# Limiting how many indirect row gathers the GpSimd queue keeps in flight in a graph-attention kernel

A Trainium2 kernel in raw Bass, reviewed for correctness before it was run.

## The reference

~~~python
import numpy as np
import jax
import jax.numpy as jnp
def _softmax(x, axis=-1):
    return jax.nn.softmax(x, axis=axis)
def _gelu(x):
    return jax.nn.gelu(x, approximate=True)
def _silu(x):
    return jax.nn.silu(x)
def _sigmoid(x):
    return jax.nn.sigmoid(x)
def _layernorm(x, axis=-1, eps=1e-5):
    m = jnp.mean(x, axis=axis, keepdims=True)
    v = jnp.var(x, axis=axis, keepdims=True)
    return (x - m) / jnp.sqrt(v + eps)
def _scatter_add(tgt, idx, src, axis=0):
    return tgt.at[idx].add(src)
def _segment_sum(src, seg, n):
    return jax.ops.segment_sum(src, seg, n)
kernel_name = 'mk_adj_preln_d1_adj_256_b18c82'
def setup_inputs(seed: int = 0):
    np.random.seed(seed)
    _w = jnp.asarray
    def _rec_inputs():
        import jax
        import jax.numpy as jnp
        _gk = jax.random.key(seed)
        x = -0.000929 + 1 * jax.random.normal(jax.random.fold_in(_gk, 1), (8192, 256), jnp.float32)
        _w = (1.0 + jnp.arange(8192, dtype=jnp.float32)) ** -0.5
        _w = _w / _w.mean()
        _pij = jnp.clip(0.00195312 * _w[:, None] * _w[None, :], 0.0, 1.0)
        _a = jax.random.uniform(jax.random.fold_in(_gk, 2), (8192, 8192)) < _pij
        _a = jnp.logical_or(_a, jnp.eye(8192, dtype=bool))
        _af = _a.astype(jnp.float32)
        _af = _af * jax.random.uniform(jax.random.fold_in(_gk, 3), (8192, 8192), jnp.float32, 0.05, 1)
        adj = _af
        return x, adj
    x, adj = _rec_inputs()
    def _L0_gnn_setup():
        import jax, jax.numpy as jnp
        import numpy as np
        N = 4096
        IN = 256
        H = 8
        D = 32
        ALPHA = 0.2
        key = jax.random.key(seed)
        ks = jax.random.split(key, 9)
        xav = lambda k, sh: jax.random.normal(k, sh, jnp.float32) * np.float32(np.sqrt(2.0 / (sh[0] + sh[-1])))
        return {'x': jax.random.normal(ks[0], (N, IN), jnp.float32), 'adj_matrix': jax.random.uniform(ks[1], (N, N), jnp.float32), 'W': xav(ks[2], (H * D, IN)), 'We': xav(ks[3], (H, 1)), 'be': jnp.zeros((H,), jnp.float32), 'a_src': xav(ks[4], (H, D)), 'a_dst': xav(ks[5], (H, D)), 'Wr': xav(ks[6], (H * D, IN)), 'br': jnp.zeros((H * D,), jnp.float32)}
    _L0_gnn_all = _L0_gnn_setup()
    _L0_gnn_in = {k: v for k, v in _L0_gnn_all.items() if k in ('W', 'We', 'be', 'a_src', 'a_dst', 'Wr', 'br', )}
    del _L0_gnn_all
    return {
        "x": x,
        "adj": adj,
        "L0_gnn_W": _L0_gnn_in["W"],
        "L0_gnn_We": _L0_gnn_in["We"],
        "L0_gnn_be": _L0_gnn_in["be"],
        "L0_gnn_a_src": _L0_gnn_in["a_src"],
        "L0_gnn_a_dst": _L0_gnn_in["a_dst"],
        "L0_gnn_Wr": _L0_gnn_in["Wr"],
        "L0_gnn_br": _L0_gnn_in["br"],
    }
def reference(x, adj, L0_gnn_W, L0_gnn_We, L0_gnn_be, L0_gnn_a_src, L0_gnn_a_dst, L0_gnn_Wr, L0_gnn_br):
    import jax
    import jax.numpy as jnp
    def _L0_gnn_ref(x, adj_matrix, W, We, be, a_src, a_dst, Wr, br):
        import jax, jax.numpy as jnp
        import numpy as np
        N = 4096
        IN = 256
        H = 8
        D = 32
        ALPHA = 0.2
        n = x.shape[0]
        h = (x @ W.T).reshape(n, H, D)
        s_src = jnp.einsum('nhd,hd->nh', h, a_src)
        s_dst = jnp.einsum('nhd,hd->nh', h, a_dst)
        attn = s_src[:, None, :] + s_dst[None, :, :]
        attn = attn + adj_matrix[:, :, None] * We[:, 0] + be
        mask = (adj_matrix > 0)[:, :, None]
        attn = jnp.where(mask, attn, -jnp.inf)
        attn = jax.nn.leaky_relu(attn, ALPHA)
        attn = jax.nn.softmax(attn, axis=1)
        h_out = jnp.einsum('ijh,jhd->ihd', attn, h).reshape(n, H * D)
        return h_out + x @ Wr.T + br
    h = jnp.maximum(_layernorm(x, axis=-1), 0.0)
    x = x + _L0_gnn_ref(h, adj, L0_gnn_W, L0_gnn_We, L0_gnn_be, L0_gnn_a_src, L0_gnn_a_dst, L0_gnn_Wr, L0_gnn_br)
    return x
_drawn_inputs = setup_inputs
def setup_inputs(seed=0):
    import zlib
    import numpy as np
    out = dict(_drawn_inputs(seed))
    spreads = {'L0_gnn_be': (0.0, 2.0), 'L0_gnn_br': (0.0, 0.1)}
    factors = {'L0_gnn_We': 2.95, 'L0_gnn_a_src': 2.996}
    for name, (base, spread) in spreads.items():
        noise = np.random.default_rng([zlib.crc32(name.encode()), seed]).standard_normal(out[name].shape)
        drawn = base * np.exp(spread * noise) if base else spread * noise
        out[name] = jnp.asarray(drawn.astype(out[name].dtype))
    for name, factor in factors.items():
        out[name] = (out[name] * factor).astype(out[name].dtype)
    return out
~~~

## The kernel before

This version passed the check below.

Parts that the change does not touch are left out, as marked.

~~~python
from contextlib import ExitStack
import numpy as np
import concourse.bass as bass
from concourse import mybir
ALU = mybir.AluOpType
ACT = mybir.ActivationFunctionType
F32 = mybir.dt.float32
U32 = mybir.dt.uint32
I32 = mybir.dt.int32
AX_X = mybir.AxisListType.X
P = 128
N = 8192
IN = 256
H = 8
D = 32
HD = H * D
TILES = N // P
UNITS = TILES // 2
ROW = HD + H
ALPHA = 0.2
EPS = 1e-5
NEG = -1e30
PAD = 64
JBITS = 17
LOW = (1 << JBITS) - 1
GSLOTS = 94
PIECES = 8
PIECE = N // PIECES
FIRST = 1
PHASES = [(1, 2, 75, 45, 2.2), (2, 3, 61, 30, 1.8), (3, 4, 58, 22, 1.8), (4, 5, 50, 22, 1.8), (5, 6, 44, 22, 1.8),
          (6, 7, 42, 22, 1.8), (7, 8, 40, 22, 1.8), (8, 14, 36, 18, 1.6), (14, 20, 29, 14, 1.8),
          (20, 32, 25, 14, 1.8), (32, 54, 23, 9, 1.8), (54, 60, 22, 9, 1.8), (60, 64, 18, 9, 1.8)]
PHASES = [(t, t + 1, K, segs, power) for t0, t1, K, segs, power in PHASES for t in range(t0, t1)]
KMAX = 8 * (max(p[2] for p in PHASES) // 8 + 1)
VMAX = 8 * max(p[3] for p in PHASES)
DVE_PRE_END = 20
GROUP = 8
HALF = N // 2
class Phase:
    def __init__(self, spec, landed):
        self.t0, self.t1, self.K, self.segs, self.power = spec
        self.n = self.t1 - self.t0
        self.c0 = self.t0 - FIRST
        self.rounds = self.K // 8 + 1
        self.act_slots = 10 if self.K < 20 or self.K > 38 else 14 if self.K < 32 else 16
        self.dve_pre = self.t0 < DVE_PRE_END
        self.parts = 2 if self.K < 30 else 3 if self.K < 40 else 8
        self.landed = landed
        self.loop = self.n > 1
    def dve_parts(self):
        n = self.K - self.act_slots
        cuts = [n * i // self.parts for i in range(self.parts + 1)]
        return list(zip(cuts[:-1], cuts[1:]))
    def slots(self, b, lo, hi):
        if self.loop:
            return [(lo, self.half[b] + lo, hi - lo)]
        at, n = (self.start + lo) % GSLOTS, hi - lo
        first = min(n, GSLOTS - at)
        return [(lo, at, first)] + ([(lo + first, 0, n - first)] if n > first else [])
    def slot(self, b, k):
        return self.slots(b, k, k + 1)[0][1]
def plan():
    landed, phases, at, owner, half = [0, 0], [], 0, [None] * GSLOTS, None
    part_sums = 0
    for spec in PHASES:
        ph = Phase(spec, list(landed))
        assert ph.n == 1 or ph.n >= 4 and ph.n % 2 == 0
        ph.parts_before = sum(q.n * q.parts for q in phases)
        ph.act_before = sum(q.n * q.act_slots for q in phases)
        if ph.loop:
            if half is None:
                first = ph.c0 % 2
                half = [0, GSLOTS // 2] if first == 0 else [GSLOTS // 2, 0]
                for c in (ph.c0, ph.c0 + 1):
                    assert all(o is None or o[2] < c for o in owner[half[c % 2]:half[c % 2] + GSLOTS // 2 - (c == ph.c0)])
            assert ph.K <= GSLOTS // 2
            ph.half = half
        else:
            assert half is None
            ph.start = at
            ph.free_at = [owner[ph.slot(0, k)] for k in range(ph.K)]
            for n, (lo, hi) in enumerate(ph.dve_parts()):
                for k in range(lo, hi):
                    owner[ph.slot(0, k)] = ("part_sum", part_sums + n + 1, ph.c0 + 1)
            for k in range(ph.K - ph.act_slots, ph.K):
                owner[ph.slot(0, k)] = ("tile_sum", ph.c0 + 1, ph.c0 + 1)
            part_sums += ph.parts
            at = (at + ph.K) % GSLOTS
        for c in range(ph.c0, ph.c0 + ph.n):
            landed[c % 2] += 16 * ph.K
        phases.append(ph)
    return phases
def segments(n, power):
    bounds = [0]
    for s in range(1, n + 1):
        bounds.append(max(bounds[-1] + 8, int(round(N * (s / n) ** power))))
    return bounds
def gat_kernel(nc, x, adj, W, We, be, a_src, a_dst, Wr, br, out):
    table = nc.dram_tensor("table", (N + PAD, ROW), F32, kind="Internal").ap()
    resid = nc.dram_tensor("resid", (N, HD), F32, kind="Internal").ap()
    dst_rows = nc.dram_tensor("dst_rows", (H, N), F32, kind="Internal").ap()
    with ExitStack() as ctx:
        phases = plan()
        def sb(name, shape, dt=F32):
            return ctx.enter_context(nc.sbuf_tensor(name, shape, dt))
        def sem(name):
            return ctx.enter_context(nc.semaphore(name))
        banks = ctx.enter_context(nc.psum_tensor("banks", [P, 8, 512], F32))
        ps_hnT = banks[:, 0:2, :].rearrange("p u (b n) -> p u b n", b=2)
        ps_hd = banks[:, 2:6, 0:ROW + H].rearrange("p (u b) n -> p u b n", u=2)
        ps_dst = banks[:, 2:6, 384:512].rearrange("p (u b) n -> p u b n", u=2)
        ps_res = banks[:, 6:8, :].rearrange("p u (b n) -> p u b n", b=2)
        ps_w, ps_w2 = banks[:, 6, :], banks[:, 7, :]
        ps_sum = banks[:, 0:2, 0:HD]
        ps_pt = [banks[:, q, :] for q in (2, 3, 6, 7)]
        ps_acc = banks[0:D, 4:6, 0:P]
        ps_out = banks[:, 4:6, 256:256 + D]
        ps_flag, ps_flag_row = banks[:, 6, :], banks[:, 7, :]
        ident = sb("ident", [P, P])
        ones = sb("ones", [P, P])
        w_all = sb("w_all", [P, 2, 528])
        eps = sb("eps", [P, 1])
        br_all = sb("br_all", [P, HD])
        be_all = sb("be_all", [P, H])
        we_all = sb("we_all", [P, H])
        seg_base = {(n, w): sb(f"seg_base{n}", [P, n * 8]) for n, w in sorted({(ph.segs, ph.power) for ph in phases})}
        s_all = sb("s_all", [P, TILES, H])
        flags = sb("flags", [P, TILES])
        flagT = sb("flagT", [TILES, 1])
        flag_row = sb("flag_row", [1, TILES], I32)
        group_row = sb("group_row", [1, TILES // GROUP], I32)
        adj_sb = sb("adj_sb", [P, 2, N])
        gath = sb("gath", [P, GSLOTS, ROW])
        work = sb("work", [P, max(5 * VMAX + 4 * KMAX, 2 * TILES * D)])
        val8, idx8, jpad, key_lo, key_hi = (work[:, i * VMAX:(i + 1) * VMAX] for i in range(5))
        idx8, jpad, key_lo, key_hi = (w.bitcast(U32) for w in (idx8, jpad, key_lo, key_hi))
        slot_lo, slot_hi, jcol, far = (work[:, 5 * VMAX + i * KMAX:5 * VMAX + (i + 1) * KMAX] for i in range(4))
        slot_lo, slot_hi, jcol = (w.bitcast(U32) for w in (slot_lo, slot_hi, jcol))
        offs = sb("offs", [P, 2, KMAX], U32)
        aval = sb("aval", [P, 2, KMAX], U32)
        ahi = sb("ahi", [P, KMAX], U32)
        off_mask = sb("off_mask", [P, 2, KMAX])
        pre = sb("pre", [P, 2, KMAX * H])
        prob = sb("prob", [P, KMAX * H])
        flag8 = sb("flag8", [P, 1])
        rmax = sb("rmax", [P, H])
        rsum = sb("rsum", [P, H])
        rinv = sb("rinv", [P, H])
        res_sb = sb("res_sb", [P, 2, HD])
        out_sb = sb("out_sb", [P, 2, HD])
        gflat = gath[:, :, :].rearrange("p k r -> p (k r)")
        at = [0]
        def part(width):
            at[0] += width
            return gflat[:, at[0] - width:at[0]]
        w_sb = part(2 * IN).rearrange("p (q n) -> p q n", q=2)
        wr_sb = part(2 * IN).rearrange("p (q n) -> p q n", q=2)
        a_blk = part(32).rearrange("p (q n) -> p q n", q=2)
        x_sb = part(4 * 2 * IN).rearrange("p (u b n) -> p u b n", u=4, b=2)
        hn = part(2 * 2 * IN).rearrange("p (u b n) -> p u b n", u=2, b=2)
        hnT = part(2 * 2 * IN).rearrange("p (u b n) -> p u b n", u=2, b=2)
        hd_sb = part(2 * 2 * (ROW + H)).rearrange("p (u b n) -> p u b n", u=2, b=2)
        rt_sb = part(2 * 2 * HD).rearrange("p (u b n) -> p u b n", u=2, b=2)
        dst_sb = part(2 * 2 * P).rearrange("p (u b n) -> p u b n", u=2, b=2)
# ... lines 165 to 185 left out
        S = {n: sem(n) for n in (
# ... lines 187 to 189 left out
            "hd_out0", "hd_out1", "res_out0", "res_out1", "dst_out0", "dst_out1", "gath_zero", "pad_out", "base_set",
            "adj_in0", "adj_in1", "maxed", "scanned", "jadd", "jshift", "keyed", "masked_keys", "sorted_",
            "dec1", "dec2", "decoded", "az1", "az2", "pre_done", "flag_a", "flag_b",
            "gath_in0", "gath_in1", "z1", "z2", "z3", "z_ready", "exped", "summed_p", "recip", "normed",
            "weighted", "part_sum", "tile_sum", "out_copied", "out_st0", "out_st1", "res_in0", "res_in1",
            "fl_t", "fl_max", "fl_row", "fl_ready", "gr_ready", "act_weighted", "flag_init",
            "d_adj", "d_free", "d_mask", "d_ot", "d_oT", "d_dst0", "d_dst1", "d_w", "d_h0", "d_h1", "d_acc", "d_u1", "d_m1", "d_m2", "d_m", "d_leak", "d_own", "d_src", "d_exp",
            "d_tr", "d_ev", "d_used", "d_pv", "d_sum", "d_rec", "d_fin", "d_res", "d_out")}
        def hold(eng, semaphore, value):
            eng.wait_ge(semaphore, value)
            eng.sem_inc(S["held"], 1)
        def flagged_tiles(eng, body):
            with eng.Fori(0, TILES // GROUP) as gr:
                some = eng.value_load(group_row[0:1, bass.ds(gr, 1)], min_val=0, max_val=1)
                with eng.If(some > 0):
                    with eng.Fori(0, GROUP) as r:
                        t = gr * GROUP + r
                        flag = eng.value_load(flag_row[0:1, bass.ds(t, 1)], min_val=0, max_val=1)
                        with eng.If(flag > 0):
                            body(eng, t)
        def prepare(eng, e, ph, c, t, b):
            K = ph.K
            pv = pre[:, b, 0:K * H].rearrange("p (k h) -> p k h", h=H)
            e.tensor_tensor(pv, aval[:, b, 0:K].bitcast(F32).unsqueeze(2).to_broadcast([P, K, H]),
                            we_all[:, :].unsqueeze(1).to_broadcast([P, K, H]), ALU.mult).then_inc(S["az1"], 1)
            eng.wait_ge(S["az1"], c + 1)
            e.tensor_tensor(pv, pv, s_all[:, bass.ds(t, 1), :].to_broadcast([P, K, H]), ALU.add
                            ).then_inc(S["az2"], 1)
            eng.wait_ge(S["az2"], c + 1)
            e.tensor_tensor(pv, pv, off_mask[:, b, 0:K].unsqueeze(2).to_broadcast([P, K, H]), ALU.add
                            ).then_inc(S["pre_done"], 1)
        load_adj = lambda t: adj[bass.ts(t, P), :]
        by_unit = lambda a, u: a[bass.ts(u, 2 * P), :].rearrange("(b p) n -> p b n", p=P)
        block = ctx.enter_context(nc.Block())
        @block.sync
        def _(sp):
            sp.dma_start(w_sb, W.rearrange("(q p) n -> p q n", p=P)).then_inc(S["w_in"], 16)
            sp.dma_start(wr_sb, Wr.rearrange("(q p) n -> p q n", p=P)).then_inc(S["w_in"], 16)
            sp.dma_start(br_all[:, :], br.partition_broadcast(P)).then_inc(S["small_in"], 16)
            sp.dma_start(be_all[:, :], be.partition_broadcast(P)).then_inc(S["small_in"], 16)
            sp.dma_start(we_all[:, :], We.rearrange("h a -> (h a)").partition_broadcast(P)).then_inc(S["small_in"], 16)
            sp.wait_ge(S["blk_zero"], 1)
            for q in range(2):
                for r in range(4):
                    h = 4 * q + r
                    for o, a in ((0, a_dst), (H, a_src)):
                        sp.dma_start(a_blk[D * r:D * r + D, q, o + h:o + h + 1],
                                     a[h, :].rearrange("(d a) -> d a", a=1)).then_inc(S["blk_in"], 16)
            with sp.Fori(0, UNITS // 4) as i:
                for q in range(4):
                    u = 4 * i + q
                    sp.wait_ge(S["x_free"], u + 1)
                    sp.dma_start(x_sb[:, q, :, :], by_unit(x, u)).then_inc(S[f"x_in{q}"], 16)
            for ph in phases:
                def load(j):
                    t, c = j + ph.t0, j + ph.c0
                    b = (ph.c0 + (j if isinstance(j, int) else parity)) % 2
                    if not isinstance(c, int) or c >= 2:
                        sp.wait_ge(S["scanned"], c - 1)
                    for n in range(PIECES):
                        cols = slice(n * PIECE, (n + 1) * PIECE)
                        sp.dma_start(adj_sb[:, b, cols], load_adj(t)[:, cols]).then_inc(S[f"adj_in{b}"], 16)
                if not ph.loop:
                    load(0)
                else:
                    with sp.Fori(0, ph.n // 2) as i:
                        for parity in range(2):
                            load(2 * i + parity)
            sp.sem_inc(S["d_free"], 1)
            sp.sem_inc(S["d_u1"], 2)
            done = sp.alloc_register("dense_sp")
            sp.reg_mov(done, 0)
            sp.wait_ge(S["gr_ready"], 1)
            def dense_tile(sp, t):
                    n = sp.snap(done)
                    sp.wait_ge(S["d_free"], n + 1)
                    sp.dma_start(a_t, load_adj(t)).then_inc(S["d_adj"], 16)
                    sp.dma_start(dres[:, :], resid[bass.ts(t, P), :]).then_inc(S["d_res"], 16)
                    with sp.Fori(0, H // 2) as hp:
                        for b in range(2):
                            g = n * H + hp * 2 + b
                            h = hp * 2 + b
                            for r in range(2):
                                sp.wait_ge(S["d_u1"], g * 2 + (r + 1))
                                sp.dma_start(dst_bc[:, r * HALF:(r + 1) * HALF],
                                             dst_rows[bass.ds(h, 1), r * HALF:(r + 1) * HALF].partition_broadcast(P)[:, 0, :]
                                             ).then_inc(S[f"d_dst{r}"], 16)
                            sp.wait_ge(S["d_pv"], g + 1)
                            sp.dma_start(h_sb[b][:, :].rearrange("p (c d) -> p c d", d=D),
                                         table[PAD:, :].rearrange("(c p) r -> p c r", p=P)[:, :, bass.ts(h, D)]
                                         ).then_inc(S[f"d_h{b}"], 16)
                    sp.reg_add(done, done, 1)
            flagged_tiles(sp, dense_tile)
        @block.gpsimd
        def _(pool):
            pool.memset(ones[:, :], 1.0).then_inc(S["ones_set"], 1)
            pool.memset(eps[:, :], EPS).then_inc(S["eps_set"], 1)
            pool.memset(a_blk, 0.0).then_inc(S["blk_zero"], 1)
            pool.memset(flags[:, :], 1.0).then_inc(S["flag_init"], 1)
            for (n, power), base in seg_base.items():
                bounds = segments(n, power)
                for s in range(n):
                    last = pool.memset(base[:, 8 * s:8 * s + 8], float(bounds[s] + PAD))
            last.then_inc(S["base_set"], 1)
            pool.wait_ge(S["ones_set"], 1)
            pool.affine_select(out=ident[:, :], in_=ones[:, :], compare_op=ALU.is_equal, fill=0.0,
                               base=0, pattern=[[-1, P]], channel_multiplier=1).then_inc(S["ident_set"], 1)
            pool.wait_ge(S["small_in"], 48)
            with pool.Fori(0, UNITS // 2) as i:
                for q in range(2):
                    u = 2 * i + q
                    pool.wait_ge(S["hd_copied"], u + 1)
                    pool.dma_start(by_unit(table[PAD:, :], u), hd_sb[:, q, :, 0:ROW]).then_inc(S[f"hd_out{q}"], 16)
                    pool.wait_ge(S["dst_copied"], u + 1)
                    pool.dma_start(dst_rows[:, bass.ts(u, 2 * P)].rearrange("h (b p) -> h b p", b=2),
                                   dst_sb[0:H, q, :, :]).then_inc(S[f"dst_out{q}"], 16)
                    pool.wait_ge(S["res_done"], u + 1)
                    nc.gpsimd.tensor_tensor(rt_sb[:, q, :, :], rt_sb[:, q, :, :],
                                            br_all[:, :].unsqueeze(1).to_broadcast([P, 2, HD]), ALU.add
                                            ).then_inc(S["br_added"], 1)
                    pool.wait_ge(S["br_added"], u + 1)
                    pool.dma_start(by_unit(resid, u), rt_sb[:, q, :, :]).then_inc(S[f"res_out{q}"], 16)
            for b in range(2):
                for q in ("hd_out", "dst_out", "res_out"):
                    pool.wait_ge(S[f"{q}{b}"], 16 * (UNITS // 2))
            pool.memset(gflat, 0.0).then_inc(S["gath_zero"], 1)
            pool.wait_ge(S["gath_zero"], 1)
            pool.dma_start(table[0:PAD, :], gath[0:PAD, 0, :]).then_inc(S["pad_out"], 16)
            pool.wait_ge(S["pad_out"], 16)
            def gather(ph, j, b):
                c, t, K = j + ph.c0, j + ph.t0, ph.K
                pool.wait_ge(S["decoded"], c + 1)
                if not ph.dve_pre:
                    prepare(pool, nc.gpsimd, ph, c, t, b)
                waited = {"part_sum": 0, "tile_sum": 0}
                if ph.loop:
                    hold(pool, S["tile_sum"], c - 1)
                for k in range(K):
                    if not ph.loop and ph.free_at[k]:
                        summed, value, _ = ph.free_at[k]
                        if value > waited[summed]:
                            waited[summed] = value
                            pool.wait_ge(S[summed], value)
                    pool.indirect_dma_start(
                        gath[:, ph.slot(b, k), :], None, table[:, :],
                        bass.IndirectOffsetOnAxis(ap=offs[:, b, k:k + 1], axis=0),
                        bounds_check=N + PAD - 1, oob_is_err=False).then_inc(S[f"gath_in{b}"], 16)
            for ph in phases:
                if not ph.loop:
                    gather(ph, 0, ph.c0 % 2)
                else:
                    with pool.Fori(0, ph.n // 2) as i:
                        for q in range(2):
                            gather(ph, 2 * i + q, (ph.c0 + q) % 2)
            done = pool.alloc_register("dense_pool")
            pool.reg_mov(done, 0)
            pool.wait_ge(S["gr_ready"], 1)
            def dense_tile(pool, t):
                    n = pool.snap(done)
                    hold(pool, S["d_mask"], n + 1)
                    with pool.Fori(0, H) as h:
                        for r in range(2):
                            pool.wait_ge(S[f"d_dst{r}"], n * (16 * H) + (h * 16 + 16))
                            half = slice(r * HALF, (r + 1) * HALF)
                            nc.gpsimd.tensor_tensor(dst_bc[:, half], dst_bc[:, half], bias_m[:, half], ALU.add
                                                    ).then_inc(S["d_w"], 1)
                    pool.reg_add(done, done, 1)
            flagged_tiles(pool, dense_tile)
        @block.vector
        def _(dve):
            v = nc.vector
            for c in range(2):
                dve.wait_ge(S["wt_done"], c + 1)
                v.tensor_copy(w_all[:, c, 0:HD], ps_w[:, 0:HD])
                v.tensor_copy(w_all[:, c, 272:528], ps_w[:, HD:2 * HD])
                v.tensor_copy(w_all[:, c, HD:HD + 16], ps_w2[:, 0:16]).then_inc(S["wt_copied"], 1)
            dve.sem_inc(S["x_free"], 4)
            dve.wait_ge(S["small_in"], 48)
            def normalize(u, q):
                i = u // 4 if isinstance(u, int) else u >> 2
                dve.wait_ge(S[f"x_in{q}"], 16 * i + 16)
                for b in range(2):
                    last = v.bn_stats(stat[:, q, b, :], x_sb[:, q, b, :])
                last.then_inc(S["bn_done"], 1)
                hold(dve, S["bn_done"], u + 1)
                for b in range(2):
                    last = v.bn_aggr(mv[:, q, b, :], stat[:, q, b, :])
                last.then_inc(S["mv_done"], 1)
                dve.wait_ge(S["sd_done"], u + 1)
                v.reciprocal(rstd[:, q, :], sdev[:, q, :]).then_inc(S["rstd_done"], 1)
                dve.wait_ge(S["rstd_done"], u + 1)
                if not isinstance(u, int) or u >= 2:
                    dve.wait_ge(S["hnT_ps"], u - 1)
                for b in range(2):
                    last = v.tensor_scalar(hn[:, q % 2, b, :], x_sb[:, q, b, :], mv[:, q, b, 0:1],
                                           rstd[:, q, b:b + 1], ALU.subtract, ALU.mult)
                last.then_inc(S["hn_done"], 1)
            def add_biases(u, q):
                dve.wait_ge(S["hd_copied"], u + 1)
                v.tensor_tensor(s_all[:, bass.ts(u, 2), :], hd_sb[:, q % 2, :, ROW:ROW + H],
                                be_all[:, :].unsqueeze(1).to_broadcast([P, 2, H]), ALU.add).then_inc(S["s_done"], 1)
                if not isinstance(u, int):
                    dve.wait_ge(S[f"res_out{q % 2}"], (u >> 1) * 16)
                elif u >= 2:
                    dve.wait_ge(S[f"res_out{q % 2}"], u // 2 * 16)
                v.tensor_tensor(rt_sb[:, q % 2, :, :], ps_res[:, q % 2, :, :], x_sb[:, q, :, :], ALU.add
                                ).then_inc(S["res_done"], 1)
                hold(dve, S["res_done"], u + 1)
                dve.sem_inc(S["x_free"], 1)
            for u in range(4):
                normalize(u, u % 4)
                if u >= 2:
                    add_biases(u - 2, (u - 2) % 4)
            with dve.Fori(1, UNITS // 4) as i:
                for q in range(4):
                    normalize(4 * i + q, q)
                    add_biases(4 * i + (q - 2), (q - 2) % 4)
            for u in range(UNITS - 2, UNITS):
                add_biases(u, u % 4)
            dve.wait_ge(S["base_set"], 1)
            dve.wait_ge(S["flag_init"], 1)
            dve.wait_ge(S["s_done"], UNITS)
            sorted_before, r = [], 0
            for ph in phases:
                sorted_before.append(r)
                r += ph.n * 2 * ph.rounds
            def halved(c):
                return c // 2 if isinstance(c, int) else c >> 1
            def find(p, j, b):
                ph = phases[p]
                c = j + ph.c0
                VN = 8 * ph.segs
                bounds = segments(ph.segs, ph.power)
                hold(dve, S[f"adj_in{b}"], (halved(c) + 1) * 16 * PIECES)
                a = adj_sb[:, b, :]
                for s in range(ph.segs):
                    last = v.max(val8[:, 8 * s:8 * s + 8], a[:, bounds[s]:bounds[s + 1]])
                last.then_inc(S["maxed"], 1)
                hold(dve, S["maxed"], c + 1)
                for s in range(ph.segs):
                    last = v.max_index(idx8[:, 8 * s:8 * s + 8], val8[:, 8 * s:8 * s + 8],
                                       a[:, bounds[s]:bounds[s + 1]])
                last.then_inc(S["scanned"], 1)
                v.tensor_reduce(flag8[:, :], val8[:, 0:VN].rearrange("p (s e) -> p s e", e=8)[:, :, 7],
                                AX_X, ALU.max).then_inc(S["flag_a"], 1)
                dve.wait_ge(S["scanned"], c + 1)
                v.tensor_tensor(jpad[:, 0:VN], idx8[:, 0:VN], seg_base[ph.segs, ph.power][:, :], ALU.add).then_inc(S["jadd"], 1)
                dve.wait_ge(S["jadd"], c + 1)
                v.scalar_tensor_tensor(out=jpad[:, 0:VN], in0=val8[:, 0:VN], scalar=0.0, in1=jpad[:, 0:VN],
                                       op0=ALU.is_gt, op1=ALU.mult).then_inc(S["masked_keys"], 1)
                dve.wait_ge(S["masked_keys"], c + 1)
                v.tensor_scalar(idx8[:, 0:VN], jpad[:, 0:VN], JBITS, None, ALU.logical_shift_left
                                ).then_inc(S["jshift"], 1)
                dve.wait_ge(S["jshift"], c + 1)
                vb = val8[:, 0:VN].bitcast(U32)
                v.scalar_tensor_tensor(out=key_lo[:, 0:VN], in0=vb, scalar=LOW, in1=idx8[:, 0:VN],
                                       op0=ALU.bitwise_and, op1=ALU.bitwise_or)
                v.scalar_tensor_tensor(out=key_hi[:, 0:VN], in0=vb, scalar=JBITS, in1=idx8[:, 0:VN],
                                       op0=ALU.logical_shift_right, op1=ALU.bitwise_or).then_inc(S["keyed"], 1)
                hold(dve, S["keyed"], c + 1)
            def sort_step(p, j, m):
                ph = phases[p]
                K, R, VN, q = ph.K, ph.rounds, 8 * ph.segs, m // 2
                kl, kh = key_lo[:, 0:VN].bitcast(F32), key_hi[:, 0:VN].bitcast(F32)
                sl, sh = slot_lo[:, 8 * q:8 * q + 8].bitcast(F32), slot_hi[:, 8 * q:8 * q + 8].bitcast(F32)
                if m:
                    hold(dve, S["sorted_"], j * (2 * R) + (sorted_before[p] + m))
                if m % 2 == 0:
                    v.max(sl, kl)
                    v.max(sh, kh).then_inc(S["sorted_"], 1)
                elif q < R - 1:
                    v.match_replace(kl, sl, kl, 0.0)
                    v.match_replace(kh, sh, kh, 0.0).then_inc(S["sorted_"], 1)
                else:
                    v.tensor_scalar(jcol[:, 0:K], slot_lo[:, 0:K], JBITS, None, ALU.logical_shift_right
                                    ).then_inc(S["sorted_"], 1)
            def decode(p, j, b):
                ph = phases[p]
                c, t, K = j + ph.c0, j + ph.t0, ph.K
                hold(dve, S["sorted_"], j * (2 * ph.rounds) + (sorted_before[p] + 2 * ph.rounds))
                v.tensor_scalar(far[:, 0:K], jcol[:, 0:K], 1.0, float(2 * N), ALU.is_lt, ALU.mult)
# ... lines 471 to 485 left out
            def softmax_step(p, j, b, m):
                ph = phases[p]
                c, K = j + ph.c0, ph.K
                z, pr = pre[:, b, 0:K * H], prob[:, 0:K * H]
                zv, prv = (w.rearrange("p (k h) -> p k h", h=H) for w in (z, pr))
                zh, prh = (w.rearrange("p (k h) -> p h k", h=H) for w in (z, pr))
                if m == 0:
                    if isinstance(j, int):
                        turn = (j - (b - ph.c0) % 2) // 2
                    else:
                        turn = j >> 1
                    dve.wait_ge(S[f"gath_in{b}"], turn * (16 * K) + (ph.landed[b] + 16 * K))
                    dve.wait_ge(S["pre_done"], c + 1)
                    for k, at, n in ph.slots(b, 0, K):
# ... lines 500 to 522 left out
            def weight(p, j, b):
                ph = phases[p]
                c = j + ph.c0
                dve.wait_ge(S["normed"], c + 1)
                for lo, hi in ph.dve_parts():
# ... lines 528 to 531 left out
                    last.then_inc(S["weighted"], 1)
            par = lambda ph, q: (ph.c0 + q) % 2
            order = [(p, j) for p, ph in enumerate(phases) for j in range(ph.n)]
            def step(p, j, b, pn, jn):
                steps = 0 if pn is None else 2 * phases[pn].rounds
                if pn is not None:
                    find(pn, jn, b)
# ... lines 539 to 545 left out
            for c in range(2):
                p, j = order[c]
                find(p, j, c)
                for m in range(2 * phases[p].rounds):
                    sort_step(p, j, m)
                decode(p, j, c)
            for p, ph in enumerate(phases):
                if ph.loop:
                    with dve.Fori(0, ph.n // 2 - 1) as i:
                        for q in range(2):
                            step(p, 2 * i + q, par(ph, q), p, 2 * i + (q + 2))
                for j in range(ph.n - 2 if ph.loop else 0, ph.n):
                    c = ph.c0 + j
                    step(p, j, c % 2, *(order[c + 2] if c + 2 < len(order) else (None, None)))
            dve.wait_ge(S["fl_t"], 1)
            v.tensor_reduce(flagT[:, :], ps_flag[0:TILES, 0:P], AX_X, ALU.max).then_inc(S["fl_max"], 1)
# ... lines 562 to 569 left out
            def dense_tile(dve, t):
# ... lines 571 to 574 left out
                    def scores(g, h, b):
# ... lines 576 to 583 left out
                        for r in range(2):
                            hold(dve, S["d_src"] if r else S["d_own"], g + 1)
                            hold(dve, S["d_w"], g * 2 + (r + 1))
                            v.tensor_tensor_reduce(u[r], u[r], dst_bc[:, r * HALF:(r + 1) * HALF], 1.0, -3e38,
# ... lines 588 to 612 left out
                    G = n * H
# ... lines 614 to 626 left out
        def _(act):
# ... lines 628 to 635 left out
            def copies(u, q):
                act.wait_ge(S["proj_done"], u + 1)
                if not isinstance(u, int) or u >= 2:
                    half = u // 2 if isinstance(u, int) else u >> 1
                    act.wait_ge(S[f"hd_out{q % 2}"], half * 16)
                    act.wait_ge(S[f"dst_out{q % 2}"], half * 16)
# ... lines 642 to 665 left out
            def exps(p, j, b):
                ph = phases[p]
                c, K = j + ph.c0, ph.K
                act.wait_ge(S["z_ready"], c + 1)
                s.activation(prob[:, 0:K * H], pre[:, b, 0:K * H], ACT.Exp).then_inc(S["exped"], 1)
# ... lines 671 to 676 left out
            def store(p, j, b):
                ph = phases[p]
                c, t = j + ph.c0, j + ph.t0
                act.wait_ge(S["tile_sum"], c + 1)
                if not isinstance(c, int):
# ... lines 682 to 684 left out
                s.activation(out_sb[:, b, :], ps_sum[:, b, :], ACT.Copy).then_inc(S["out_copied"], 1)
                if not isinstance(t, int) or t + 2 < TILES:
                    load_res(t + 2, b)
                act.wait_ge(S["out_copied"], c + 1)
                act.dma_start(out[bass.ts(t, P), :], out_sb[:, b, :]).then_inc(S[f"out_st{b}"], 16)
            load_res(FIRST, 0)
            load_res(FIRST + 1, 1)
            par = lambda ph, q: (ph.c0 + q) % 2
            exps(0, 0, 0)
            for p, ph in enumerate(phases):
                if ph.loop:
                    with act.Fori(0, ph.n // 2 - 1) as i:
# ... lines 697 to 700 left out
                    store(p, ph.n - 2, par(ph, 0))
                if p + 1 < len(phases):
                    exps(p + 1, 0, par(phases[p + 1], 0))
                store(p, ph.n - 1, par(ph, ph.n - 1))
            for b in range(2):
# ... lines 706 to 709 left out
            def dense_tile(act, t):
# ... lines 711 to 738 left out
                    G = n * H
# ... lines 740 to 754 left out
        def _(pe):
# ... lines 756 to 777 left out
            def maps(u, q):
                pe.wait_ge(S["hnT_done"], u + 1)
                if not isinstance(u, int) or u >= 2:
                    pe.wait_ge(S["dst_copied"], u - 1)
                    pe.wait_ge(S["res_done"], u - 1)
# ... lines 783 to 803 left out
            def tile_sums(ph, j, b):
                c, K = j + ph.c0, ph.K
                pe.wait_ge(S[f"res_in{b}"], (c // 2 if isinstance(c, int) else c >> 1) * 16 + 16)
                if not isinstance(c, int) or c >= 2:
                    pe.wait_ge(S["out_copied"], c - 1)
                m.matmul(ps_sum[:, b, :], ident[:, :], res_sb[:, b, :], start=True, stop=False)
# ... lines 810 to 821 left out
                last.then_inc(S["tile_sum"], 1)
            for ph in phases:
                if not ph.loop:
                    tile_sums(ph, 0, ph.c0 % 2)
                else:
                    with pe.Fori(0, ph.n // 2) as i:
                        for q in range(2):
                            tile_sums(ph, 2 * i + q, (ph.c0 + q) % 2)
            pe.wait_ge(S["flag_b"], TILES - FIRST)
            m.transpose(ps_flag[0:TILES, 0:P], flags[:, :], ident[:, :]).then_inc(S["fl_t"], 1)
# ... lines 832 to 839 left out
            def dense_tile(pe, t):
                    n = pe.snap(done)
                    def turn_back(g, b):
                        hold(pe, S["d_ot"], g + 1)
                        m.transpose(ps_out[:, b, :], ot_sb[:, b, :], ident[0:D, 0:D]).then_inc(S["d_oT"], 1)
                    def head(h, b, landed, first=False):
                        g = n * H + h
                        pe.wait_ge(S[f"d_h{b}"], n * (16 * H // 2) + landed)
                        hv = h_sb[b][:, :].rearrange("p (c d) -> p c d", d=D)
                        def weighted(q):
# ... lines 850 to 879 left out
_INS = ["x", "adj", "L0_gnn_W", "L0_gnn_We", "L0_gnn_be", "L0_gnn_a_src", "L0_gnn_a_dst", "L0_gnn_Wr", "L0_gnn_br"]
_OUTS = [((N, HD), "float32")]
def kernel(**inputs):
# ... lines 883 to 888 left out
    for name in _INS:
        a = _np.ascontiguousarray(inputs[name])
        arrays[f"in_{name}_dram"] = a
        args.append(nc.dram_tensor(f"in_{name}_dram", a.shape, _mybir.dt.from_np(a.dtype), kind="ExternalInput").ap())
    for i, (shape, dtype) in enumerate(_OUTS):
        dt = _mybir.dt.from_np(_np.dtype(dtype))
        args.append(nc.dram_tensor(f"out_{i}_dram", shape, dt, kind="ExternalOutput").ap())
# ... lines 896 to 900 left out
~~~

## The change

The gather stage on GpSimd issues one indirect DMA per neighbour slot, 18 to 75 for each tile, and so far the queue itself never waits on `gath_in{b}` to limit how many are outstanding at once. The change adds a window of `AHEAD = 4`: before gather k is issued, the queue waits until the completion count covers the gather four places earlier. For the first four slots of a tile the window reaches back into the previous tile, using that tile's parity semaphore and its `landed` base. Offsets, slots, data and all consumers stay as they were.

~~~diff
--- before.py
+++ after.py
@@ -25,8 +25,9 @@
 LOW = (1 << JBITS) - 1
 GSLOTS = 94
 PIECES = 8
 PIECE = N // PIECES
+AHEAD = 4
 FIRST = 1
 PHASES = [(1, 2, 75, 45, 2.2), (2, 3, 61, 30, 1.8), (3, 4, 58, 22, 1.8), (4, 5, 50, 22, 1.8), (5, 6, 44, 22, 1.8),
           (6, 7, 42, 22, 1.8), (7, 8, 40, 22, 1.8), (8, 14, 36, 18, 1.6), (14, 20, 29, 14, 1.8),
           (20, 32, 25, 14, 1.8), (32, 54, 23, 9, 1.8), (54, 60, 22, 9, 1.8), (60, 64, 18, 9, 1.8)]
@@ -321,16 +322,20 @@
                 pool.wait_ge(S["decoded"], c + 1)
                 if not ph.dve_pre:
                     prepare(pool, nc.gpsimd, ph, c, t, b)
                 waited = {"part_sum": 0, "tile_sum": 0}
+                q = phases.index(ph)
                 if ph.loop:
                     hold(pool, S["tile_sum"], c - 1)
                 for k in range(K):
                     if not ph.loop and ph.free_at[k]:
                         summed, value, _ = ph.free_at[k]
                         if value > waited[summed]:
                             waited[summed] = value
                             pool.wait_ge(S[summed], value)
+                    if q or k >= AHEAD:
+                        back, row = (ph, k - AHEAD) if k >= AHEAD else (phases[q - 1], phases[q - 1].K + k - AHEAD)
+                        pool.wait_ge(S[f"gath_in{back.c0 % 2}"], back.landed[back.c0 % 2] + 16 * (row + 1))
                     pool.indirect_dma_start(
                         gath[:, ph.slot(b, k), :], None, table[:, :],
                         bass.IndirectOffsetOnAxis(ap=offs[:, b, k:k + 1], axis=0),
                         bounds_check=N + PAD - 1, oob_is_err=False).then_inc(S[f"gath_in{b}"], 16)
~~~

## The check

The check is the build for the chip, then a run in the instruction-level simulator with its race detector on. The run must end, and the outputs must be finite and agree with the reference within bounds. The ways it can end:

A. it passes
B. a data race: two accesses to the same memory (SBUF, PSUM or DRAM) that nothing orders, a PSUM bank conflict among them
C. a semaphore race: a wait that different increments can meet, or an increment or clear that is not ordered with a wait and can change what the wait sees
D. deadlock or hang: instructions wait on each other for ever, whether the build finds the cycle, the simulator stops, or the run times out
E. NaN or inf turns up in an output or on the way
F. wrong values: finite, but they differ from the reference by more than the check allows
G. a read of memory that was never written or still holds another tile's data, or an access out of bounds
H. the build refuses the kernel: no space, an operand or instruction that the hardware rules do not allow, or a check of the builder such as low-precision accumulation
I. the chip stops the program with an error

## The review, before the run

**Loop form.** The added wait contains no `j`, so it would be wrong inside a `Fori` over tiles. `PHASES` is re-expanded to `(t, t + 1, ...)`, so every phase has `n == 1`, `ph.loop` is False, and the loop branch of `gather` is never built. `phases.index(ph)` compares by identity, and `q` is local to `gather`. Safe.

**Values.** `ph.landed` is copied before the phase's own increments are added. For k >= 4 the wait is `landed[c0 % 2] + 16 * (k - 3)`.

For k < 4 it uses the previous phase, with row `K_prev + k - 4`. For tile 1 after tile 0 (K = 75), k = 0 waits for `gath_in0 >= 16 * 72`, and k = 3 waits for `16 * 75`. The parity and base are right. The `if q or k >= AHEAD` guard skips the first four gathers, which have no predecessor.

**Deadlock.** Every awaited increment comes from a gather already issued on this queue. Those gathers need no further instruction to finish. The older `part_sum` and `tile_sum` waits are unchanged and come before the new one. DVE needs the whole tile's count and still gets it. No cycle.

**Slots and data.** `gath` slots are still released by `free_at`. `offs` is still ordered by `decoded`. DVE still reads gathered rows only after the full `turn * (16 * K) + (ph.landed[b] + 16 * K)`. The new waits only delay issue, so they create no new memory hazard and change no value. `bounds_check`, shapes and dtypes are untouched. The final semaphore values are unchanged too, at about 14,000 per parity.

**What a partial count means.** This is the place that deserves the least trust. All gathers of one tile increment the same semaphore: `.then_inc(S[f"gath_in{b}"], 16)`.

Take the first tile. Gathers 0, 1, 2 and 3 are issued without a wait between them, each adding 16 to `gath_in0`. At k = 4 the queue waits for `gath_in0 >= 16`. Nothing orders the completion of the four. Gather 0 can supply the 16, but so can gather 2, or a mix of single-engine increments from several.

At general k, k gathers have been issued on the semaphore and the wait asks for k - 3 of them. Any of the outstanding ones can satisfy it. The intended meaning, that gather k - 4 has landed, does not follow.

The Trainium skill's DMA page says that two in-flight DMAs sharing one semaphore can satisfy an intermediate threshold out of order. It also says that issuing through the same queue does not order completions, and it asks for one semaphore per in-flight slot.

The rest of the kernel keeps to that rule. `x_in0..3`, `adj_in0/1`, `hd_out0/1` and `d_dst0/1` each have one DMA outstanding, or are awaited only at the full count of a batch, as with `16 * PIECES`. The old wait on `gath_in{b}` was also a full batch count, because the next tile of that parity needs a later `decoded`. The added waits are the first in the visible code to stop at a count inside an unordered batch.

No data access depends on which gather landed, so the arithmetic would probably come out right. The race detector judges the wait itself, and this wait can be met by different increments. The way out is that the detector treats one GpSimd queue's completions as ordered; in that case the kernel should pass unchanged.

**Build.** Consecutive `wait_ge` calls before an indirect DMA already existed, so the extra one is an ordinary instruction.

Chances: A 21%, B 3%, C 69%, D 3%, E 0.5%, F 1%, G 0.5%, H 1.5%, I 0.5%.

Forecast: C

## The result

The version failed with a semaphore race.

~~~text
SemaphoreRace: Pool (I-1062) waits for semaphore $154 gath_in0 >= 16, which can be met by Pool (I-1050) (incremented it to 16) and also by Pool (I-1059) (incremented it to 64): on hardware the wait may pass after either.
~~~

## The repair

A later version passed the same check. Against the failing version:

~~~diff
--- before.py
+++ after.py
@@ -18,59 +18,59 @@
 UNITS = TILES // 2
 ROW = HD + H
 ALPHA = 0.2
 EPS = 1e-5
 NEG = -1e30
 PAD = 64
 JBITS = 17
 LOW = (1 << JBITS) - 1
 GSLOTS = 94
+LANES = 4
 PIECES = 8
 PIECE = N // PIECES
-AHEAD = 4
 FIRST = 1
 PHASES = [(1, 2, 75, 45, 2.2), (2, 3, 61, 30, 1.8), (3, 4, 58, 22, 1.8), (4, 5, 50, 22, 1.8), (5, 6, 44, 22, 1.8),
           (6, 7, 42, 22, 1.8), (7, 8, 40, 22, 1.8), (8, 14, 36, 18, 1.6), (14, 20, 29, 14, 1.8),
           (20, 32, 25, 14, 1.8), (32, 54, 23, 9, 1.8), (54, 60, 22, 9, 1.8), (60, 64, 18, 9, 1.8)]
 PHASES = [(t, t + 1, K, segs, power) for t0, t1, K, segs, power in PHASES for t in range(t0, t1)]
 KMAX = 8 * (max(p[2] for p in PHASES) // 8 + 1)
 VMAX = 8 * max(p[3] for p in PHASES)
 DVE_PRE_END = 20
 GROUP = 8
 HALF = N // 2
 class Phase:
-    def __init__(self, spec, landed):
+    def __init__(self, spec, g0):
         self.t0, self.t1, self.K, self.segs, self.power = spec
         self.n = self.t1 - self.t0
         self.c0 = self.t0 - FIRST
         self.rounds = self.K // 8 + 1
         self.act_slots = 10 if self.K < 20 or self.K > 38 else 14 if self.K < 32 else 16
         self.dve_pre = self.t0 < DVE_PRE_END
         self.parts = 2 if self.K < 30 else 3 if self.K < 40 else 8
-        self.landed = landed
+        self.g0 = g0
         self.loop = self.n > 1
     def dve_parts(self):
         n = self.K - self.act_slots
         cuts = [n * i // self.parts for i in range(self.parts + 1)]
         return list(zip(cuts[:-1], cuts[1:]))
     def slots(self, b, lo, hi):
         if self.loop:
             return [(lo, self.half[b] + lo, hi - lo)]
         at, n = (self.start + lo) % GSLOTS, hi - lo
         first = min(n, GSLOTS - at)
         return [(lo, at, first)] + ([(lo + first, 0, n - first)] if n > first else [])
     def slot(self, b, k):
         return self.slots(b, k, k + 1)[0][1]
 def plan():
-    landed, phases, at, owner, half = [0, 0], [], 0, [None] * GSLOTS, None
+    gathers, phases, at, owner, half = 0, [], 0, [None] * GSLOTS, None
     part_sums = 0
     for spec in PHASES:
-        ph = Phase(spec, list(landed))
+        ph = Phase(spec, gathers)
         assert ph.n == 1 or ph.n >= 4 and ph.n % 2 == 0
         ph.parts_before = sum(q.n * q.parts for q in phases)
         ph.act_before = sum(q.n * q.act_slots for q in phases)
         if ph.loop:
             if half is None:
                 first = ph.c0 % 2
                 half = [0, GSLOTS // 2] if first == 0 else [GSLOTS // 2, 0]
                 for c in (ph.c0, ph.c0 + 1):
                     assert all(o is None or o[2] < c for o in owner[half[c % 2]:half[c % 2] + GSLOTS // 2 - (c == ph.c0)])
@@ -81,20 +81,19 @@
             ph.start = at
             ph.free_at = [owner[ph.slot(0, k)] for k in range(ph.K)]
             for n, (lo, hi) in enumerate(ph.dve_parts()):
                 for k in range(lo, hi):
                     owner[ph.slot(0, k)] = ("part_sum", part_sums + n + 1, ph.c0 + 1)
             for k in range(ph.K - ph.act_slots, ph.K):
                 owner[ph.slot(0, k)] = ("tile_sum", ph.c0 + 1, ph.c0 + 1)
             part_sums += ph.parts
             at = (at + ph.K) % GSLOTS
-        for c in range(ph.c0, ph.c0 + ph.n):
-            landed[c % 2] += 16 * ph.K
+        gathers += ph.K
         phases.append(ph)
     return phases
 def segments(n, power):
     bounds = [0]
     for s in range(1, n + 1):
         bounds.append(max(bounds[-1] + 8, int(round(N * (s / n) ** power))))
     return bounds
 def gat_kernel(nc, x, adj, W, We, be, a_src, a_dst, Wr, br, out):
     table = nc.dram_tensor("table", (N + PAD, ROW), F32, kind="Internal").ap()
@@ -185,19 +184,19 @@
         dres = prob[:, 0:HD]
         dout = prob[:, HD:2 * HD]
         S = {n: sem(n) for n in (
             "ones_set", "held", "ident_set", "blk_zero", "blk_in", "w_in", "small_in", "wt_done", "wt_copied",
             "x_in0", "x_in1", "x_in2", "x_in3", "x_free", "bn_done", "mv_done", "sd_done", "eps_set", "rstd_done", "hn_done", "hnT_ps", "hnT_done",
             "proj_done", "hd_copied", "dst_copied", "s_done", "res_done", "br_added",
             "hd_out0", "hd_out1", "res_out0", "res_out1", "dst_out0", "dst_out1", "gath_zero", "pad_out", "base_set",
             "adj_in0", "adj_in1", "maxed", "scanned", "jadd", "jshift", "keyed", "masked_keys", "sorted_",
             "dec1", "dec2", "decoded", "az1", "az2", "pre_done", "flag_a", "flag_b",
-            "gath_in0", "gath_in1", "z1", "z2", "z3", "z_ready", "exped", "summed_p", "recip", "normed",
+            "landed0", "landed1", "landed2", "landed3", "z1", "z2", "z3", "z_ready", "exped", "summed_p", "recip", "normed",
             "weighted", "part_sum", "tile_sum", "out_copied", "out_st0", "out_st1", "res_in0", "res_in1",
             "fl_t", "fl_max", "fl_row", "fl_ready", "gr_ready", "act_weighted", "flag_init",
             "d_adj", "d_free", "d_mask", "d_ot", "d_oT", "d_dst0", "d_dst1", "d_w", "d_h0", "d_h1", "d_acc", "d_u1", "d_m1", "d_m2", "d_m", "d_leak", "d_own", "d_src", "d_exp",
             "d_tr", "d_ev", "d_used", "d_pv", "d_sum", "d_rec", "d_fin", "d_res", "d_out")}
         def hold(eng, semaphore, value):
             eng.wait_ge(semaphore, value)
             eng.sem_inc(S["held"], 1)
         def flagged_tiles(eng, body):
             with eng.Fori(0, TILES // GROUP) as gr:
@@ -317,34 +316,33 @@
             pool.wait_ge(S["gath_zero"], 1)
             pool.dma_start(table[0:PAD, :], gath[0:PAD, 0, :]).then_inc(S["pad_out"], 16)
             pool.wait_ge(S["pad_out"], 16)
             def gather(ph, j, b):
                 c, t, K = j + ph.c0, j + ph.t0, ph.K
                 pool.wait_ge(S["decoded"], c + 1)
                 if not ph.dve_pre:
                     prepare(pool, nc.gpsimd, ph, c, t, b)
                 waited = {"part_sum": 0, "tile_sum": 0}
-                q = phases.index(ph)
                 if ph.loop:
                     hold(pool, S["tile_sum"], c - 1)
                 for k in range(K):
                     if not ph.loop and ph.free_at[k]:
                         summed, value, _ = ph.free_at[k]
                         if value > waited[summed]:
                             waited[summed] = value
                             pool.wait_ge(S[summed], value)
-                    if q or k >= AHEAD:
-                        back, row = (ph, k - AHEAD) if k >= AHEAD else (phases[q - 1], phases[q - 1].K + k - AHEAD)
-                        pool.wait_ge(S[f"gath_in{back.c0 % 2}"], back.landed[back.c0 % 2] + 16 * (row + 1))
+                    lane, turn = (ph.g0 + k) % LANES, (ph.g0 + k) // LANES
+                    if turn:
+                        pool.wait_ge(S[f"landed{lane}"], 16 * turn)
                     pool.indirect_dma_start(
                         gath[:, ph.slot(b, k), :], None, table[:, :],
                         bass.IndirectOffsetOnAxis(ap=offs[:, b, k:k + 1], axis=0),
-                        bounds_check=N + PAD - 1, oob_is_err=False).then_inc(S[f"gath_in{b}"], 16)
+                        bounds_check=N + PAD - 1, oob_is_err=False).then_inc(S[f"landed{lane}"], 16)
             for ph in phases:
                 if not ph.loop:
                     gather(ph, 0, ph.c0 % 2)
                 else:
                     with pool.Fori(0, ph.n // 2) as i:
                         for q in range(2):
                             gather(ph, 2 * i + q, (ph.c0 + q) % 2)
             done = pool.alloc_register("dense_pool")
             pool.reg_mov(done, 0)
@@ -489,23 +487,20 @@
                     dve.wait_ge(S["decoded"], c + 1)
                     prepare(dve, v, ph, c, t, b)
             def softmax_step(p, j, b, m):
                 ph = phases[p]
                 c, K = j + ph.c0, ph.K
                 z, pr = pre[:, b, 0:K * H], prob[:, 0:K * H]
                 zv, prv = (w.rearrange("p (k h) -> p k h", h=H) for w in (z, pr))
                 zh, prh = (w.rearrange("p (k h) -> p h k", h=H) for w in (z, pr))
                 if m == 0:
-                    if isinstance(j, int):
-                        turn = (j - (b - ph.c0) % 2) // 2
-                    else:
-                        turn = j >> 1
-                    dve.wait_ge(S[f"gath_in{b}"], turn * (16 * K) + (ph.landed[b] + 16 * K))
+                    for lane in range(LANES):
+                        dve.wait_ge(S[f"landed{lane}"], 16 * ((ph.g0 + K - lane + LANES - 1) // LANES))
                     dve.wait_ge(S["pre_done"], c + 1)
                     for k, at, n in ph.slots(b, 0, K):
                         last = v.tensor_tensor(zv[:, k:k + n, :], zv[:, k:k + n, :], gath[:, at:at + n, HD:ROW], ALU.add)
                     last.then_inc(S["z1"], 1)
                 elif m == 1:
                     dve.wait_ge(S["z1"], c + 1)
                     v.scalar_tensor_tensor(out=z, in0=z, scalar=ALPHA, in1=z, op0=ALU.mult, op1=ALU.max
                                            ).then_inc(S["z2"], 1)
                 elif m == 2:
~~~

## Why

**The lines.** Every gather of a tile ends in `.then_inc(S[f"gath_in{b}"], 16)`. Before each gather from k = 4 on, the change adds a wait on the same semaphore at a count that leaves earlier gathers outstanding:

`pool.wait_ge(S[f"gath_in{back.c0 % 2}"], back.landed[back.c0 % 2] + 16 * (row + 1))`

**The arithmetic of the message.** The first phase has `c0 = 0`, so parity 0 and `landed` 0. The guard `if q or k >= AHEAD` skips k = 0 to 3, so four gathers go out with no wait on `gath_in0`. At 16 each they take it to 16, 32, 48 and 64, of which the message shows the first and the last.

At k = 4, `row` is 0 and the wait asks for 0 + 16 * 1 = 16. Only this added wait asks for 16 on `gath_in0`, so I-1062 is the wait at k = 4 of the first tile. The increment to 16 (I-1050) is the first on that semaphore. The increment to 64 (I-1059) is the fourth.

Nothing orders the completion of those four gathers. The wait is meant to say that gather 0 has landed, but any of the four can supply the 16. The Trainium skill's DMA page gives the same picture: two DMAs in flight on one semaphore can fill an intermediate count between them, and a shared queue does not order their completion.

The fault does not stop at k = 4. At each k >= 4 of the first tile, k gathers have been issued and the wait asks for k - 3 of them. At the start of the second tile, k = 0 asks for 16 * 72 of the 75 issued. Only k = 3 there asks for all 16 * 75, a count that just one state can reach. The run shows the k = 4 report only.

**What the repair does.** It deals the gathers over four semaphores with `lane, turn = (ph.g0 + k) % LANES, (ph.g0 + k) // LANES`, where `g0` counts all earlier gathers. Before the gather of number `turn` on a lane, the queue waits for `16 * turn`. That is the sum of every increment issued so far on that lane, so each lane has at most one gather in flight. Reaching the threshold now does mean that the gather four places back has landed.

This is a cure and not a silencing. The window of four stays, and the wait gets the meaning it was written for.

The consumer had to follow, because `gath_in{b}` is gone. DVE now waits on each lane for `16 * ((ph.g0 + K - lane + LANES - 1) // LANES)`. For the first tile (K = 75) that is 19, 19, 19 and 18 gathers, which add up to 75. Gathers of the next tile may already be running on the same lanes, but the next one on a lane is issued only after the previous one was awaited. DVE's threshold therefore still has a single source.

The replacement of `landed` by `g0` and `gathers`, the new semaphore names and the removal of `q` are the bookkeeping for this. The DVE wait no longer handles a loop index. That is harmless here, since every phase has `n == 1`.

**Not settled.** The evidence does not show whether the failing version's outputs would have matched, since only the race is reported. It also does not show why the tool named the first and fourth increments and not the two between.

## On a chip

Wrong data is unlikely on a chip, because the added waits protect no memory: slots are still freed by `free_at`, and DVE still waits for the tile's full count. The harm would be a looser window than intended: by the Trainium skill's DMA page each gather's 16 increments come from engines that finish independently, so a partial count can be reached while the gather four places back is still in flight. This rests on that page and the visible code; no chip run is shown.

## The review in hindsight

The forecast was right in letter and place. The deciding step was to leave the values, which are correct, and ask what a partial count means: "Any of the outstanding ones can satisfy it." The review counted four gathers issued with no wait between them and a threshold of 16 at k = 4, the very wait that the tool reported.

It also set the added wait against the old one on `gath_in{b}`, which asked for a full batch. That explains why the version before passed with the same shared semaphore.

The doubt it left open, that the detector might treat one GpSimd queue's completions as ordered, was closed by the run. One small gap: it gave the wait at k = 3 of the second tile, `16 * 75`, without saying that this one is a full count and therefore sound.

## What to carry to other kernels

When a change adds a wait on a semaphore that several DMAs in flight increment, compare the threshold with the sum of all increments issued by then. If the threshold is smaller, and the DMAs beyond it were issued without first waiting for that count, different completions can meet it, even when all the DMAs come from one queue. To throttle to a window of n, use n semaphores in turn and wait on each for everything issued on it so far. Then recount every consumer's threshold per semaphore.
